# A change to a kernel

A Trainium2 kernel in raw Bass. Each change is traced through the code before it is run; then its result is given, and at the end why.

## The inputs

The reference program's inputs, by name, type and shape:

~~~text
x: float32 [64, 64, 128]
ctx_1024: float32 [64, 64, 128]
L0_xattn_Wq: float32 [128, 1024]
L0_xattn_Wk: float32 [128, 1024]
L0_xattn_Wv: float32 [128, 1024]
L0_xattn_Wo: float32 [1024, 128]
L0_ffn_scale: float32 [128]
L0_ffn_centroids: float32 [8, 128]
L0_ffn_up_w: float32 [8, 128, 512]
L0_ffn_down_w: float32 [8, 256, 128]
~~~

## The kernel

This version passes the check below. Parts that the changes do not touch are left out, as marked.

~~~python
from contextlib import ExitStack
import concourse.bass as bass
from concourse import mybir
F32 = mybir.dt.float32
F32R = mybir.dt.float32r
BF16 = mybir.dt.bfloat16
U32 = mybir.dt.uint32
I32 = mybir.dt.int32
ALU = mybir.AluOpType
ACT = mybir.ActivationFunctionType
AX_X = mybir.AxisListType.X
P = 128
D = 128
SEQ = 64
TOKENS = 4096
HEADS = 16
HD = 64
TILES = TOKENS // P
TPG = 4
GROUPS = TILES // TPG
GT = TPG * P
HALF = HEADS // 2 * SEQ
BLK = 32
NBLK = HEADS * SEQ // BLK
# ... lines 25 to 27 left out
EXPERTS = 8
HID = 256
ROW = 2 * D + 4
ID_AT = 2 * D
REGION = TOKENS + P
# ... lines 33 to 39 stand in the diff
    ctx_v = ctx.rearrange("(g t p) d -> g p t d", t=TPG, p=P)
    ctxt_v = ctx_t.rearrange("d (g n) -> g d n", g=GROUPS)
    table = nc.dram_tensor("sorted_rows", (EXPERTS * REGION + FT * P, ROW), F32)
    with ExitStack() as es:
        def sb(name, shape, dt=F32):
            return es.enter_context(nc.sbuf_tensor(name, shape, dt))
        def sem(name):
# ... lines 47 to 55 stand in the diff
        m_sb = sb("m_sb", [P, HEADS, D])
        upw = sb("upw", [P, EXPERTS * 2 * HID])
        downw = sb("downw", [P, EXPERTS * 2 * D])
        scale_b = sb("scale_b", [P, D])
        centT = sb("centT", [P, EXPERTS])
# ... lines 61 to 67 left out
        blk_r = sb("blk_r", [P, P], F32R)
# ... lines 69 to 76 left out
        ctxN = sb("ctxN", [P, 2, TPG, D])
# ... lines 78 to 84 left out
        gq = sb("gq", [P, 2, HEADS, GT])
        turned = sb("turned", [P, 2 * HALF])
        turned_p = sb("turned_p", [P, 2 * HALF])
# ... lines 88 to 91 left out
        max_rows = sb("max_rows", [P, 2, 2 * HALF], BF16)
        probs = sb("probs", [P, 2, 2 * HALF])
# ... lines 94 to 98 left out
        inv_rows = sb("inv_rows", [P, 2, 2 * HALF], F32R)
        ut = sb("ut", [P, 2, HEADS, P])
        weights = ut[:].rearrange("p a (b h) d -> p (a b) h d", b=2)
# ... lines 102 to 122 left out
        place = sb("place", [P, TPG, EXPERTS])
# ... lines 124 to 145 left out
        room = gq[:, 0].rearrange("p h n -> p (h n)")
# ... lines 147 to 161 left out
        xres_in = sem("xres_in")
        ctxT_in = sem("ctxT_in")
        ctxN_in = sem("ctxN_in")
# ... lines 165 to 180 left out
        xT_hi_out = sem("xT_hi_out")
        xT_lo_out = sem("xT_lo_out")
        g_ready = sem("g_ready")
        g_out = sem("g_out")
# ... lines 185 to 188 left out
        exp_done = sem("exp_done")
        inv_found = sem("inv_found")
        inv_spread = sem("inv_spread")
        inv_ready = sem("inv_ready")
        probs_ready = sem("probs_ready")
        u_ready = sem("u_ready")
        u_out = sem("u_out")
        y_ready = sem("y_ready")
        x2_done = sem("x2_done")
        xl_done = sem("xl_done")
        base_done = sem("base_done")
# ... lines 200 to 203 left out
        dots_taken = sem("dots_taken")
        onehot_done = sem("onehot_done")
        ranks_ready = sem("ranks_ready")
        ranks_taken = sem("ranks_taken")
# ... lines 208 to 218 left out
        act_done = sem("act_done")
        actT_ready = sem("actT_ready")
        actT_out = sem("actT_out")
        down_ready = sem("down_ready")
        fout_done = sem("fout_done")
# ... lines 224 to 230 stand in the diff
                    group(1 + k + 2 * i, (1 + k) % 2, True, True)
            group(GROUPS - 1, (GROUPS - 1) % 2, True, False)
        def ffn_pairs(eng, pair):
            for k in range(0, FB, 2):
                pair(k, k, 0, k)
            with eng.Fori(1, FT // FB) as i:
# ... lines 237 to 242 left out
        class Chain:
            def __init__(self, eng, sem):
                self.eng, self.sem, self.base, self.n = eng, sem, 0, 0
            def mark(self, ins):
                ins.then_inc(self.sem, 1)
                self.n += 1
            def wait(self):
                self.eng.wait_ge(self.sem, self.base + self.n)
            def then(self, ins):
                self.mark(ins)
                self.wait()
# ... lines 254 to 261 left out
        def _(sp):
# ... lines 263 to 268 left out
            sp.dma_start(ctxN[:, 0], ctx_v[0]).then_inc(ctxN_in, 16)
            sp.dma_start(xres[:, 0], x_v[0]).then_inc(xres_in, 16)
            sp.dma_start(scale_b[:], scale.to_broadcast([P, D])).then_inc(small_in, 16)
# ... lines 272 to 276 left out
            def group(g, par, has_prev, has_next):
                if not has_next:
# ... lines 279 to 282 left out
                if has_prev:
                    sp.wait_ge(x2_done, TPG * g)
                sp.dma_start(ctxT[:, 1 - par, :], ctxt_v[g + 1]).then_inc(ctxT_in, 16)
                sp.wait_ge(ctxN_in, 16 * (g + 1))
                sp.dma_start(ctxN[:, 1 - par], ctx_v[g + 1]).then_inc(ctxN_in, 16)
                sp.wait_ge(xres_in, 16 * (g + 1))
                sp.dma_start(xres[:, 1 - par], x_v[g + 1]).then_inc(xres_in, 16)
            groups(sp, group)
            sp.wait_ge(tiles_found, 1)
            sp.wait_ge(padded, 16 * EXPERTS)
            sp.wait_ge(scattered, 16 * (TILES + 1))
# ... lines 294 to 302 left out
        def _(pool):
# ... lines 304 to 311 left out
            seq.wait()
            seq.mark(nc.gpsimd.affine_select(out=ident[:], in_=ident[:], compare_op=ALU.not_equal, fill=1.0,
                                             base=0, pattern=[[-1, P]], channel_multiplier=1))
            for q in range(P // BLK):
                seq.then(nc.gpsimd.affine_select(out=id32f[:], in_=id32f[:], compare_op=ALU.not_equal, fill=1.0,
                                                 base=-BLK * q, pattern=[[-1, BLK]], channel_multiplier=1))
            for q in range(P // SEQ):
                seq.then(nc.gpsimd.memset(blk_f[q * SEQ:(q + 1) * SEQ, q * SEQ:(q + 1) * SEQ], 1.0))
            seq.mark(nc.gpsimd.iota(expert_m8[:], pattern=[[1, EXPERTS]], base=-EXPERTS, channel_multiplier=0,
                                    allow_small_or_imprecise_dtypes=True))
            seq.mark(nc.gpsimd.iota(region_of[:], pattern=[[REGION, EXPERTS]], base=0, channel_multiplier=0,
                                    allow_small_or_imprecise_dtypes=True))
            seq.mark(nc.gpsimd.iota(token_f[:], pattern=[[P, TPG]], base=0, channel_multiplier=1,
                                    allow_small_or_imprecise_dtypes=True))
            seq.mark(nc.gpsimd.iota(part_f[:], pattern=[[0, 1]], base=0, channel_multiplier=1,
                                    allow_small_or_imprecise_dtypes=True))
            seq.mark(nc.gpsimd.iota(tile_no[:], pattern=[[1, FT]], base=0, channel_multiplier=0,
                                    allow_small_or_imprecise_dtypes=True))
            seq.mark(nc.gpsimd.iota(pad_row[:, ID_AT:ID_AT + 1].bitcast(I32), pattern=[[0, 1]], base=NO_TOKEN,
                                    channel_multiplier=0))
            seq.mark(nc.gpsimd.memset(upto[:], 1.0))
            seq.mark(nc.gpsimd.memset(before_b[:], 1.0))
            seq.wait()
            seq.mark(nc.gpsimd.affine_select(out=upto[:], in_=upto[:], compare_op=ALU.is_ge, fill=0.0, base=0,
                                             pattern=[[1, EXPERTS], [-1, EXPERTS]], channel_multiplier=0))
            seq.mark(nc.gpsimd.affine_select(out=before_b[:], in_=before_b[:], compare_op=ALU.is_gt, fill=0.0,
                                             base=0, pattern=[[1, P]], channel_multiplier=-1))
            seq.wait()
            nc.gpsimd.memset(power[:], -0.5).then_inc(consts_made, 1)
            nc.gpsimd.memset(seen[:], 0.0).then_inc(consts_made, 1)
            pool.dma_start(table[EXPERTS * REGION:, :].rearrange("(t p) r -> p t r", p=P),
                           pad_row[:].unsqueeze(1).to_broadcast([P, FT, ROW])).then_inc(scattered, 16)
# ... lines 344 to 353 left out
            def spread_max(s, par):
                pool.wait_ge(max_found, 3 * (s + 1))
                if not (isinstance(s, int) and s < 2):
                    pool.wait_ge(shifted, s - 1)
                nc.gpsimd.tensor_tensor(
                    max_rows[:, par].rearrange("p (b j) -> p b j", j=BLK),
                    neg_max[:, par].unsqueeze(2).to_broadcast([P, NBLK, BLK]),
                    id32b[:].unsqueeze(1).to_broadcast([P, NBLK, BLK]), ALU.mult).then_inc(max_spread, 1)
# ... lines 362 to 368 stand in the diff
                    id32f[:].unsqueeze(1).to_broadcast([P, NBLK, BLK]), ALU.mult).then_inc(inv_spread, 1)
            def residual(g, par):
                pool.wait_ge(xl_done, TPG * (g + 1))
                nc.gpsimd.tensor_tensor(rows[:, par, :, D:2 * D], x2[:], xl[:], ALU.add).then_inc(base_done, 1)
                nc.gpsimd.tensor_copy(rows[:, par, :, ID_AT:ID_AT + 1].bitcast(U32),
                                      token_f[:].unsqueeze(2)).then_inc(base_done, 1)
                pool.wait_ge(base_done, 3 * g + 2)
                settle_p(0)
                nc.gpsimd.tensor_scalar(token_f[:], token_f[:], float(GT), None, ALU.add).then_inc(base_done, 1)
            def scatter(g, par):
                pool.wait_ge(place_done, g + 1)
                pool.wait_ge(xn_done, TPG * (g + 1))
                pool.wait_ge(base_done, 3 * (g + 1))
# ... lines 382 to 385 left out
                        in_=rows[:, par, t, :], in_offset=None).then_inc(scattered, 16)
            def group(g, par, has_prev, has_next):
                for t in range(TPG):
                    s = TPG * g + t
                    if t == 0 and has_next:
# ... lines 391 to 399 stand in the diff
                        scatter(g - 1, 1 - par)
            root_x(0)
            groups(pool, group)
            spread_inv(TILES - 1, 1)
            last = GROUPS - 1
# ... lines 405 to 427 left out
        def _(pe):
            mm = nc.tensor.matmul
            pe.wait_ge(weights_in, 64)
            for n, (left, right) in enumerate(((wqT, wkT), (wvT, wo_sb))):
                for q in range(HEADS // 4):
                    for h in (4 * q, 4 * q + 2, 4 * q + 1, 4 * q + 3):
                        r = HD * (h % 2)
                        b = banks[4 * n + 2 * (q % 2) + h % 2]
# ... lines 436 to 438 left out
                        last = mm(b[:, at:at + D], left[r:r + HD, h // 2, :], right[r:r + HD, h // 2, :],
# ... lines 440 to 444 left out
            mm(MISC[:, 0:EXPERTS], ones_f[:], cent_sq[:], start=True, stop=True).then_inc(norm_ready, 1)
            def turn_x(g):
                pe.wait_ge(ln1_done, TPG * (g + 1))
                for t in range(TPG):
                    last = nc.tensor.transpose(MISC[:, t * P:(t + 1) * P], xln[:, t, :], ident[:])
# ... lines 450 to 456 stand in the diff
                    for b in range(2):
                        last = mm(S_BANK[t % 2][half][b * SEQ:(b + 1) * SEQ, :],
                                  ctxT[:, par, t * P + b * SEQ:t * P + (b + 1) * SEQ],
                                  gq[:, par, 8 * half:8 * half + 8, t * P + b * SEQ:t * P + (b + 1) * SEQ],
                                  start=True, stop=True, skip_group_check=True)
                last.then_inc(scores_ready, 1)
            def shift(s, b):
                pe.wait_ge(max_spread, s + 1)
                for half in range(2):
# ... lines 466 to 492 stand in the diff
                    last = nc.tensor.transpose(MISC[:, t * P:(t + 1) * P], rows[:, par, t, 0:D], ident[:])
                last.then_inc(xnT_ready, 1)
            def dots(g):
                pe.wait_ge(xnT_out, g + 1)
                for t in range(TPG):
                    last = mm(MISC[:, t * EXPERTS:(t + 1) * EXPERTS], xnT[:, t * P:(t + 1) * P], centT[:],
                              start=True, stop=True)
                last.then_inc(dots_ready, 1)
            def ranks(g):
                pe.wait_ge(onehot_done, g + 1)
                n = TPG * EXPERTS
                mm(MISC[:, 0:n], before_b[:], onehot[:].rearrange("p t e -> p (t e)"), start=True, stop=False)
                mm(MISC[:, 0:n], ones_b[:], earlier[:].rearrange("p t e -> p (t e)"),
                   start=False, stop=True).then_inc(ranks_ready, 1)
            pe.wait_ge(norm_taken, 1)
            turn_x(0)
            pe.wait_ge(a_split, HEADS // 2)
# ... lines 510 to 598 stand in the diff
            pe.wait_ge(dots_taken, last + 1)
            ranks(last)
            pe.wait_ge(ranks_taken, last + 1)
            mm(MISC[:, 0:EXPERTS], ones_b[:], seen[:], start=True, stop=True).then_inc(counts_ready, 1)
            pe.wait_ge(tiles_found, 1)
            pe.wait_ge(ffn_in, 32)
            def pair(j, k, turn, static):
# ... lines 606 to 612 left out
                for n in range(2):
                    mm(UP_BANK[n][:, :], fxT[:, n * P:(n + 1) * P], upw[:, bass.ds(e[n] * (2 * HID), 2 * HID)],
# ... lines 615 to 621 left out
                for n in range(2):
# ... lines 623 to 625 left out
                    for c in range(2):
                        last = mm(DOWN_BANK[n][:, 0:D], actT[:, n, c * P:(c + 1) * P],
# ... lines 628 to 631 left out
        def _(sc):
            copy = nc.scalar.copy
            for n in range(2):
                for q in range(HEADS // 4):
                    sc.wait_ge(fold_ready, 4 * n + q + 1)
                    for r in range(2):
                        b = banks[4 * n + 2 * (q % 2) + r]
                        src = b[:, 0:2 * D].rearrange("p (k d) -> p k d", k=2)
                        if n == 0:
                            copy(a_hi[:, 4 * q + r:4 * q + r + 3:2, :], src).then_inc(a_split, 1)
                        else:
                            copy(m_sb[:, 4 * q + r:4 * q + r + 3:2, :], src).then_inc(m_copied, 1)
            def turned_x(g):
                sc.wait_ge(xT_ready, g + 1)
# ... lines 646 to 667 stand in the diff
            turned_x(0)
            for h in range(HEADS):
                queries_out(0, h, 0)
# ... lines 671 to 693 stand in the diff
                copy(fxT[:], TURN_BANK[:, 0:2 * P]).then_inc(fxT_out, 1)
                for n in range(2):
                    sc.wait_ge(up_ready, j + n + 1)
                    nc.scalar.activation(gate[:, n, :], UP_BANK[n][:, HID:2 * HID], ACT.Silu).then_inc(gated, 1)
                for n in range(2):
                    sc.wait_ge(actT_ready, j + n + 1)
                    copy(actT[:, n, :], ACT_BANK[n][:, 0:HID]).then_inc(actT_out, 1)
            ffn_pairs(sc, pair)
        @block.vector
        def _(dve):
# ... lines 704 to 708 left out
            seq.mark(v.tensor_copy(id32b[:], id32f[:]))
            seq.mark(v.tensor_copy(blk_b[:], blk_f[:]))
            seq.mark(v.tensor_copy(blk_r[:], blk_f[:]))
            seq.mark(v.tensor_copy(ones_b[:], ones_f[:]))
            seq.wait()
# ... lines 714 to 716 left out
            def statistics(src, stats, mv):
                for t in range(TPG):
                    seq.mark(v.bn_stats(stats[:, t, :], src[:, t, :]))
                seq.wait()
                settle_v()
                for t in range(TPG):
                    seq.mark(v.bn_aggr(mv[:, t, :], stats[:, t, :]))
                seq.wait()
# ... lines 725 to 728 left out
            def norm_x(g):
                dve.wait_ge(rstd1_done, g + 1)
                if not (isinstance(g, int) and g == 0):
# ... lines 732 to 735 left out
            def split_x(g):
                dve.wait_ge(xT_hi_out, g + 1)
                v.tensor_tensor(xT_lo[:], MISC[:], xT_hi[:].bitcast(F32), ALU.subtract).then_inc(xT_lo_out, 1)
            def across_halves(dst, src):
                for q in range(P // BLK):
                    seq.mark(v.tensor_copy(dst[q * BLK:(q + 1) * BLK, :], src[(q ^ 1) * BLK:((q ^ 1) + 1) * BLK, :]))
                seq.wait()
            def maxima(s, b):
                dve.wait_ge(scores_ready, s + 1)
                for half in range(2):
                    seq.mark(v.transpose(turned[:, half * HALF:(half + 1) * HALF], S_BANK[b][half][:]))
                seq.wait()
                seq.then(v.tensor_reduce(key_max[:], turned[:].rearrange("p (b k) -> p b k", k=BLK), AX_X, ALU.max))
                across_halves(key_max2, key_max)
                seq.then(v.tensor_tensor(top[:], key_max[:], key_max2[:], ALU.max))
                if not (isinstance(s, int) and s < 2):
                    dve.wait_ge(max_spread, s - 1)
                v.tensor_scalar(neg_max[:, b], top[:], -1.0, None, ALU.mult).then_inc(max_found, 1)
                dve.wait_ge(max_found, 3 * s + 1)
                for q in (1, 3):
                    r = slice(q * BLK, (q + 1) * BLK)
# ... lines 757 to 764 stand in the diff
                if not (isinstance(s, int) and s < 2):
                    dve.wait_ge(inv_spread, s - 1)
                seq.then(v.reciprocal(inv[:, b], total[:]))
                seq.then(v.tensor_copy(inv_hi[:], inv[:, b]))
                for q in (1, 3):
                    r = slice(q * BLK, (q + 1) * BLK)
# ... lines 771 to 787 stand in the diff
                statistics(x2, stats2, mv2)
                var = mv2[:, :, 1]
                seq.then(v.tensor_scalar(spread2[:, 0, :], var, LN_EPS, None, ALU.add))
                seq.then(v.reciprocal(var_inv[:], spread2[:, 0, :]))
                seq.then(v.tensor_tensor(var_inv[:], var, var_inv[:], ALU.mult))
                v.tensor_scalar(spread2[:, 1, :], var_inv[:], RMS_EPS, None, ALU.add).then_inc(spread2_done, 1)
            def norm_x2(g, par):
# ... lines 795 to 802 left out
                                           in1=scale_b[:], op0=ALU.mult, op1=ALU.mult).then_inc(xn_done, 1)
                dve.wait_ge(xn_done, TPG * (g + 1))
                for t in range(TPG):
                    seq.mark(v.tensor_tensor_reduce(square[:, t, :], rows[:, par, t, 0:D], rows[:, par, t, 0:D], 1.0, 0.0,
                                                    ALU.mult, ALU.add, norm2[:, t:t + 1]))
                seq.wait()
                seq.then(v.tensor_tensor(norms[:], norm2[:].unsqueeze(2).to_broadcast([P, TPG, EXPERTS]),
                                         cent_norm[:].unsqueeze(1).to_broadcast([P, TPG, EXPERTS]), ALU.add))
            def choose(g):
                def experts(ap):
                    return ap.unsqueeze(1).to_broadcast([P, TPG, EXPERTS])
                dve.wait_ge(dots_ready, g + 1)
                v.scalar_tensor_tensor(out=dist[:].rearrange("p t e -> p (t e)"), in0=MISC[:, 0:TPG * EXPERTS],
                                       scalar=-2.0, in1=norms[:].rearrange("p t e -> p (t e)"), op0=ALU.mult,
                                       op1=ALU.add).then_inc(dots_taken, 1)
                dve.wait_ge(dots_taken, g + 1)
                seq.then(v.tensor_reduce(least[:], dist[:], AX_X, ALU.min))
                seq.then(v.tensor_tensor(cand[:], dist[:], least[:].unsqueeze(2).to_broadcast([P, TPG, EXPERTS]),
                                         ALU.is_le))
                seq.then(v.tensor_tensor(cand[:], cand[:], experts(expert_m8[:]), ALU.mult))
                seq.then(v.tensor_reduce(chosen[:], cand[:], AX_X, ALU.min))
                seq.then(v.tensor_tensor(onehot[:], experts(expert_m8[:]),
                                         chosen[:].unsqueeze(2).to_broadcast([P, TPG, EXPERTS]), ALU.is_equal))
                seq.then(v.tensor_copy(earlier[:, 0, :], seen[:]))
                for t in range(1, TPG):
                    seq.then(v.tensor_tensor(earlier[:, t, :], earlier[:, t - 1, :], onehot[:, t - 1, :], ALU.add))
                v.tensor_tensor(seen[:], earlier[:, TPG - 1, :], onehot[:, TPG - 1, :],
                                ALU.add).then_inc(onehot_done, 1)
            def places(g, par):
                dve.wait_ge(ranks_ready, g + 1)
                v.tensor_tensor(place[:], MISC[:, 0:TPG * EXPERTS].rearrange("p (t e) -> p t e", e=EXPERTS),
                                region_of[:].unsqueeze(1).to_broadcast([P, TPG, EXPERTS]),
                                ALU.add).then_inc(ranks_taken, 1)
                dve.wait_ge(ranks_taken, g + 1)
                seq.then(v.tensor_tensor(place[:], place[:], onehot[:], ALU.mult))
                seq.then(v.tensor_reduce(place_f[:], place[:], AX_X, ALU.add))
                v.tensor_copy(place_u[:, par, :], place_f[:]).then_inc(place_done, 1)
            for q in range(HEADS // 4):
                dve.wait_ge(a_split, 2 * q + 2)
                for r in range(2):
                    b = banks[2 * (q % 2) + r]
                    v.tensor_tensor(a_lo[:, 4 * q + r:4 * q + r + 3:2, :],
                                    b[:, 0:2 * D].rearrange("p (k d) -> p k d", k=2),
                                    a_hi[:, 4 * q + r:4 * q + r + 3:2, :].bitcast(F32),
                                    ALU.subtract).then_inc(a_rest, 1)
            measure_x(0)
            norm_x(0)
# ... lines 850 to 884 stand in the diff
            with dve.Fori(0, LOOPS) as i:
                seq.loop(i, DVE_PER_TURN)
                for k in range(2):
                    group(1 + k + 2 * i, (1 + k) % 2, True, True)
# ... lines 889 to 900 stand in the diff
            places(last, last % 2)
            dve.wait_ge(counts_ready, 1)
            seq.then(v.tensor_copy(count[:], MISC[:, 0:EXPERTS]))
            seq.mark(v.tensor_tensor(pad_at[:], count[:], region_of[:], ALU.add))
            seq.then(v.tensor_scalar(count_i[:], count[:], float(P - 1), None, ALU.add))
            seq.mark(v.tensor_scalar(count_i[:], count_i[:], P.bit_length() - 1, None, ALU.logical_shift_right))
            seq.wait()
            v.tensor_scalar(pad_u[:], pad_at[:], part_f[:, 0:1], None, ALU.add).then_inc(pads_found, 1)
            seq.then(v.tensor_copy(ntile[:], count_i[:]))
            seq.then(v.tensor_tensor(upto[:], upto[:], ntile[:].unsqueeze(1).to_broadcast([P, EXPERTS, EXPERTS]),
                                     ALU.mult))
            seq.then(v.tensor_reduce(cumul[:], upto[:], AX_X, ALU.add))
            seq.then(v.tensor_tensor(done[:], tile_no[:].unsqueeze(2).to_broadcast([P, FT, EXPERTS]),
                                     cumul[:].unsqueeze(1).to_broadcast([P, FT, EXPERTS]), ALU.is_ge))
            seq.mark(v.tensor_reduce(tile_e[:], done[:], AX_X, ALU.add))
            seq.then(v.tensor_tensor(done_n[:], done[:], ntile[:].unsqueeze(1).to_broadcast([P, FT, EXPERTS]),
                                     ALU.mult))
            seq.then(v.tensor_reduce(tile_b[:], done_n[:], AX_X, ALU.add))
            seq.then(v.tensor_tensor(tile_b[:], tile_no[:], tile_b[:], ALU.subtract))
            seq.mark(v.tensor_scalar(tile_r[:], tile_e[:], float(REGION), None, ALU.mult))
            seq.then(v.tensor_scalar(tile_e[:], tile_e[:], float(EXPERTS - 1), None, ALU.min))
            seq.then(v.scalar_tensor_tensor(out=tile_r[:], in0=tile_b[:], scalar=float(P), in1=tile_r[:],
                                            op0=ALU.mult, op1=ALU.add))
            seq.mark(v.tensor_copy(t_expert[:], tile_e[:]))
            seq.then(v.tensor_copy(t_row[:], tile_r[:]))
            v.memset(spare_v[:], 0.0).then_inc(tiles_found, 1)
            def pair(j, k, turn, static):
                for n in range(2):
                    dve.wait_ge(gated, j + n + 1)
                    v.tensor_tensor(act[:, n, :], gate[:, n, :], UP_BANK[n][:, 0:HID], ALU.mult).then_inc(act_done, 1)
                for n in range(2):
                    dve.wait_ge(down_ready, j + n + 1)
# ... lines 933 to 939 stand in the diff
    from concourse import bacc
    from concourse.bass_utils import run_bass_kernel_spmd
    def lay(a):
        return np.ascontiguousarray(a)
# ... lines 944 to 963 left out
    return r.results[0]["out"].reshape(TOKENS // SEQ, SEQ, D)
~~~

## The check

Each version is built for the chip and then run in the instruction-level simulator with its race detector on. The run must end, and the outputs must be finite and agree with the reference within bounds. A version can fail by a data race, a semaphore race, a deadlock, NaN or inf, wrong values, a read of memory that it has not written, or a refusal by the build. The simulator fills memory that was never written with NaN and refuses most reads of bytes that still belong to an earlier tile.

## Change 1, to the kernel above

~~~diff
--- before.py
+++ after.py
@@ -33,7 +33,8 @@
 NO_TOKEN = 1 << 20
 FT = 40
 FB = 8
-HEADS_AT = {0: ([], []), 1: ([0, 1, 2], [3, 4, 5]), 2: ([6, 7, 8], [9, 10, 11]), 3: ([12], [13, 14, 15])}
+HEADS_AT = [[[], [], [], []], [[0], [1, 2], [3, 4], [5]], [[6], [7, 8], [9], [10]], [[11], [12, 13], [14], [15]]]
+MISC_HEADS = (1, 3, 5, 6, 8, 10, 11, 13, 15)
 LOOPS = (GROUPS - 2) // 2
 def xattn_ffn(nc, x, ctx, ctx_t, wq_t, wk_t, wv_t, wo, scale, cent_t, up_w, down_w, out):
     x_v = x.rearrange("(g t p) d -> g p t d", t=TPG, p=P)
@@ -47,9 +48,8 @@
             return es.enter_context(nc.semaphore(name))
         banks = [es.enter_context(nc.psum_tensor(f"bank{i}", [P, 512], F32)) for i in range(8)]
         S_BANK = [banks[0:2], banks[2:4]]
-        G_BANK = banks[4:6]
         Y_BANK, MISC = banks[4], banks[5]
-        U_BANK = banks[6:8]
+        U_BANK, R_BANK = banks[6], banks[7]
         TURN_BANK, UP_BANK, ACT_BANK, DOWN_BANK = banks[0], banks[2:4], banks[4:6], banks[6:8]
         a_hi = sb("a_hi", [P, HEADS, D], F32R)
         a_lo = sb("a_lo", [P, HEADS, D], F32R)
@@ -224,7 +224,9 @@
         settled = sem("settled")
         stored = [sem(f"out{k}_stored") for k in range(FB)]
         block = es.enter_context(nc.Block())
-        def groups(eng, group, per_group=None):
+        def g_bank(h):
+            return MISC if h in MISC_HEADS else Y_BANK
+        def groups(eng, group):
             group(0, 0, False, True)
             with eng.Fori(0, LOOPS) as i:
                 for k in range(2):
@@ -362,7 +364,7 @@
             def spread_inv(s, par):
                 pool.wait_ge(inv_found, 2 * (s + 1))
                 if not (isinstance(s, int) and s < 2):
-                    pool.wait_ge(inv_ready, s - 1)
+                    pool.wait_ge(inv_ready, 2 * (s - 1))
                 nc.gpsimd.tensor_tensor(
                     inv_rows[:, par].rearrange("p (b j) -> p b j", j=BLK),
                     inv[:, par].unsqueeze(2).to_broadcast([P, NBLK, BLK]),
@@ -391,9 +393,9 @@
                         root_x(g + 1)
                     if t == 2 and has_prev:
                         root_x2(g - 1)
-                    spread_max(s, t % 2)
                     if t >= 1 or has_prev:
                         spread_inv(s - 1, (t + 1) % 2)
+                    spread_max(s, t % 2)
                     if t == 2 and has_prev:
                         residual(g - 1, 1 - par)
                     if t == 3 and has_prev:
@@ -450,7 +452,7 @@
                 last.then_inc(xT_ready, 1)
             def queries(g, h, par):
                 for n, (a, b) in enumerate(((a_hi, xT_hi), (a_lo, xT_hi), (a_hi, xT_lo))):
-                    last = mm(G_BANK[h % 2][:, :], a[:, h, :], b[:], start=(n == 0), stop=(n == 2))
+                    last = mm(g_bank(h)[:, :], a[:, h, :], b[:], start=(n == 0), stop=(n == 2))
                 last.then_inc(g_ready, 1)
             def scores(s, t, par):
                 for half in range(2):
@@ -466,27 +468,28 @@
                     last = mm(S_BANK[b][half][:, :], blk_b[:], max_rows[:, b, half * HALF:(half + 1) * HALF],
                               start=False, stop=True, skip_group_check=True)
                 last.then_inc(shifted, 1)
-            def spread(s, b):
-                pe.wait_ge(inv_spread, s + 1)
-                for half in range(2):
-                    last = mm(S_BANK[b][half][:, :], blk_r[:], inv_rows[:, b, half * HALF:(half + 1) * HALF],
-                              start=True, stop=True)
-                last.then_inc(inv_ready, 1)
-            def values(s, t, par, b2):
-                pe.wait_ge(probs_ready, 2 * (s + 1))
-                for b in range(2):
-                    for half in range(2):
-                        n = 2 * b + half
-                        if not (isinstance(s, int) and s == 0 and n < 2):
-                            pe.wait_ge(u_out, 4 * s + n - 1)
-                        mm(U_BANK[half][:, :], ctxN[b * SEQ:(b + 1) * SEQ, par, t, :],
-                           probs[b * SEQ:(b + 1) * SEQ, b2, half * HALF:(half + 1) * HALF],
-                           start=True, stop=True).then_inc(u_ready, 1)
-            def project(s, b2):
-                pe.wait_ge(u_out, 4 * (s + 1))
-                for h in range(HEADS):
+            def spread(s, b, half):
+                if half == 0:
+                    pe.wait_ge(inv_spread, s + 1)
+                else:
+                    pe.wait_ge(probs_ready, 2 * s + 1)
+                mm(R_BANK[:, :], blk_r[:], inv_rows[:, b, half * HALF:(half + 1) * HALF],
+                   start=True, stop=True).then_inc(inv_ready, 1)
+            def values(s, t, par, b2, n):
+                half, b = n // 2, n % 2
+                if b == 0:
+                    pe.wait_ge(probs_ready, 2 * s + half + 1)
+                if n:
+                    pe.wait_ge(u_out, 4 * s + n)
+                mm(U_BANK[:, :], ctxN[b * SEQ:(b + 1) * SEQ, par, t, :],
+                   probs[b * SEQ:(b + 1) * SEQ, b2, half * HALF:(half + 1) * HALF],
+                   start=True, stop=True).then_inc(u_ready, 1)
+            def project(s, b2, half):
+                pe.wait_ge(u_out, 4 * s + 2 * (half + 1))
+                for h in range(HEADS // 2 * half, HEADS // 2 * (half + 1)):
                     last = mm(Y_BANK[:, 0:D], ut[:, b2, h, :], m_sb[:, h, :], start=(h == 0), stop=(h == HEADS - 1))
-                last.then_inc(y_ready, 1)
+                if half:
+                    last.then_inc(y_ready, 1)
             def turn_normed(g, par):
                 pe.wait_ge(xn_done, TPG * (g + 1))
                 for t in range(TPG):
@@ -510,89 +513,95 @@
             pe.wait_ge(xT_hi_out, 1)
             pe.wait_ge(xT_lo_out, 1)
             for h in range(HEADS):
-                if h >= 2:
-                    pe.wait_ge(g_out, h - 1)
+                before = [k for k in range(h) if g_bank(k) is g_bank(h)]
+                if before:
+                    pe.wait_ge(g_out, before[-1] + 1)
                 queries(0, h, 0)
             pe.wait_ge(ctxT_in, 16)
             pe.wait_ge(ctxN_in, 16)
+            def heads_at(g, par, has_prev, t, place):
+                for h in HEADS_AT[t][place]:
+                    bank = g_bank(h)
+                    if t == 1 and h == 0:
+                        pe.wait_ge(xT_hi_out, g + 2)
+                        pe.wait_ge(xT_lo_out, g + 2)
+                    before = [k for k in range(h) if g_bank(k) is bank]
+                    if bank is Y_BANK and not any(k in sum(HEADS_AT[t], []) for k in before):
+                        if t == 3 or has_prev:
+                            pe.wait_ge(x2_done, TPG * g + t - 2)
+                    if t == 3 and bank is MISC and h == HEADS_AT[t][0][0] and has_prev:
+                        pe.wait_ge(dots_taken, g)
+                    elif before:
+                        pe.wait_ge(g_out, HEADS * (g + 1) + before[-1] + 1)
+                    queries(g + 1, h, 1 - par)
+            def last_in(bank, t):
+                return max(h for h in sum(HEADS_AT[t], []) if g_bank(h) is bank)
             def group(g, par, has_prev, has_next):
                 for t in range(TPG):
                     s = TPG * g + t
-                    before, after = HEADS_AT[t] if has_next else ([], [])
-                    if t == 3 and has_prev:
-                        dots(g - 1)
                     if t == 0:
                         pe.wait_ge(g_out, HEADS * (g + 1))
                         pe.wait_ge(ctxT_in, 16 * (g + 1))
+                    if t == 3 and has_prev:
+                        dots(g - 1)
                     if t >= 2 or has_prev:
-                        pe.wait_ge(probs_ready, 2 * (s - 1))
+                        pe.wait_ge(exp_done, 2 * (s - 1))
                     scores(s, t, par)
+                    tv, pv = (t - 2, par) if t >= 2 else (t + 2, 1 - par)
+                    if t >= 2 or has_prev:
+                        spread(s - 2, t % 2, 0)
+                    if has_next:
+                        heads_at(g, par, has_prev, t, 0)
                     if t >= 1 or has_prev:
                         shift(s - 1, (t + 1) % 2)
-                    if t == 1 and has_next:
-                        pe.wait_ge(xT_hi_out, g + 2)
-                        pe.wait_ge(xT_lo_out, g + 2)
-                    for h in before:
-                        heads_out(g, t, h, before, has_prev)
-                        queries(g + 1, h, 1 - par)
-                    if t == 2 and not has_prev:
-                        pe.wait_ge(ctxN_in, 16)
+                    if t >= 2 or has_prev:
+                        spread(s - 2, t % 2, 1)
+                        if t == 2:
+                            pe.wait_ge(ctxN_in, 16 * (g + 1))
+                        values(s - 2, tv, pv, t % 2, 0)
+                    if has_next:
+                        heads_at(g, par, has_prev, t, 1)
+                    if t >= 2 or has_prev:
+                        values(s - 2, tv, pv, t % 2, 1)
+                    if has_next:
+                        heads_at(g, par, has_prev, t, 2)
+                    if t >= 2 or has_prev:
+                        values(s - 2, tv, pv, t % 2, 2)
+                        if has_next and HEADS_AT[t][0]:
+                            pe.wait_ge(g_out, HEADS * (g + 1) + last_in(Y_BANK, t) + 1)
+                        elif not (isinstance(g, int) and s <= 2):
+                            pe.wait_ge(x2_done, s - 2)
+                        project(s - 2, t % 2, 0)
+                        values(s - 2, tv, pv, t % 2, 3)
+                    if has_next:
+                        heads_at(g, par, has_prev, t, 3)
+                    if t == 0 and has_next:
+                        turn_x(g + 1)
+                    if t >= 2 or has_prev:
+                        project(s - 2, t % 2, 1)
                     if t == 2 and has_prev:
-                        pe.wait_ge(ctxN_in, 16 * (g + 1))
-                    if t >= 2:
-                        values(s - 2, t - 2, par, t % 2)
-                    elif has_prev:
-                        values(s - 2, t + 2, 1 - par, t % 2)
-                    for h in after:
-                        heads_out(g, t, h, before, has_prev)
-                        queries(g + 1, h, 1 - par)
-                    if t >= 1 or has_prev:
-                        spread(s - 1, (t + 1) % 2)
+                        if has_next:
+                            pe.wait_ge(g_out, HEADS * (g + 1) + last_in(MISC, t) + 1)
+                        turn_normed(g - 1, 1 - par)
                     if t == 3 and has_prev:
                         if has_next:
-                            pe.wait_ge(g_out, HEADS * (g + 2))
+                            pe.wait_ge(g_out, HEADS * (g + 1) + last_in(MISC, t) + 1)
                         else:
                             pe.wait_ge(dots_taken, g)
                         ranks(g - 1)
-                    if t >= 2 or has_prev:
-                        if before:
-                            pe.wait_ge(g_out, HEADS * (g + 1) + max(h for h in before + after if h % 2 == 0) + 1)
-                        if not (isinstance(g, int) and s <= 2):
-                            pe.wait_ge(x2_done, s - 2)
-                        project(s - 2, t % 2)
-                    if t == 0 and has_next:
-                        if has_prev:
-                            pe.wait_ge(g_out, HEADS * (g + 1))
-                        turn_x(g + 1)
-                    if t == 2 and has_prev:
-                        if has_next:
-                            pe.wait_ge(g_out, HEADS * (g + 1) + 12)
-                        else:
-                            pe.wait_ge(ranks_taken, g - 1)
-                        turn_normed(g - 1, 1 - par)
-            def heads_out(g, t, h, before, has_prev):
-                first = h in HEADS_AT[t][0][:2] if h % 2 == 0 else h == min(k for k in sum(HEADS_AT[t], []) if k % 2)
-                if not first:
-                    pe.wait_ge(g_out, HEADS * (g + 1) + h - 1)
-                elif h % 2 == 0:
-                    if t == 3 or has_prev:
-                        pe.wait_ge(x2_done, TPG * g + t - 2)
-                    pe.wait_ge(g_out, HEADS * (g + 1) + h - 1)
-                elif t == 2:
-                    pe.wait_ge(g_out, HEADS * (g + 1) + h - 1)
-                elif t == 3 and has_prev:
-                    pe.wait_ge(dots_taken, g)
             groups(pe, group)
-            s = TILES
             last = GROUPS - 1
-            shift(s - 1, 1)
-            values(s - 2, 2, last % 2, 0)
-            spread(s - 1, 1)
-            pe.wait_ge(x2_done, s - 2)
-            project(s - 2, 0)
-            values(s - 1, 3, last % 2, 1)
-            pe.wait_ge(x2_done, s - 1)
-            project(s - 1, 1)
+            for s in (TILES, TILES + 1):
+                spread(s - 2, s % 2, 0)
+                if s == TILES:
+                    shift(s - 1, 1)
+                spread(s - 2, s % 2, 1)
+                for n in range(3):
+                    values(s - 2, TPG + s - 2 - TILES, last % 2, s % 2, n)
+                pe.wait_ge(x2_done, s - 2)
+                project(s - 2, s % 2, 0)
+                values(s - 2, TPG + s - 2 - TILES, last % 2, s % 2, 3)
+                project(s - 2, s % 2, 1)
             pe.wait_ge(ranks_taken, last)
             turn_normed(last, last % 2)
             dots(last)
@@ -646,22 +655,19 @@
                 copy(xT_hi[:], MISC[:]).then_inc(xT_hi_out, 1)
             def queries_out(g, h, par):
                 sc.wait_ge(g_ready, HEADS * g + h + 1)
-                copy(gq[:, par, h, :], G_BANK[h % 2][:]).then_inc(g_out, 1)
+                copy(gq[:, par, h, :], g_bank(h)[:]).then_inc(g_out, 1)
             def exps(s, b):
                 sc.wait_ge(shifted, s + 1)
-                if not (isinstance(s, int) and s < 2):
-                    sc.wait_ge(u_ready, 4 * (s - 1))
                 for half in range(2):
                     nc.scalar.activation(probs[:, b, half * HALF:(half + 1) * HALF], S_BANK[b][half][:],
                                          ACT.Exp, scale=SCORE_SCALE).then_inc(exp_done, 1)
-            def values_out(s, b2):
-                if not (isinstance(s, int) and s < 2):
+            def values_out(s, b2, n):
+                half, b = n // 2, n % 2
+                if n == 0 and not (isinstance(s, int) and s < 2):
                     sc.wait_ge(y_ready, s - 1)
-                for b in range(2):
-                    for half in range(2):
-                        sc.wait_ge(u_ready, 4 * s + 2 * b + half + 1)
-                        copy(ut[:, b2, 8 * half:8 * half + 8, b * SEQ:(b + 1) * SEQ],
-                             U_BANK[half][:].rearrange("p (h q) -> p h q", q=SEQ)).then_inc(u_out, 1)
+                sc.wait_ge(u_ready, 4 * s + n + 1)
+                copy(ut[:, b2, 8 * half:8 * half + 8, b * SEQ:(b + 1) * SEQ],
+                     U_BANK[:].rearrange("p (h q) -> p h q", q=SEQ)).then_inc(u_out, 1)
             def normed_out(g):
                 sc.wait_ge(xnT_ready, g + 1)
                 copy(xnT[:], MISC[:]).then_inc(xnT_out, 1)
@@ -671,23 +677,32 @@
             def group(g, par, has_prev, has_next):
                 for t in range(TPG):
                     s = TPG * g + t
-                    before, after = HEADS_AT[t] if has_next else ([], [])
+                    valued = t >= 2 or has_prev
+                    def heads(place):
+                        for h in HEADS_AT[t][place] if has_next else []:
+                            queries_out(g + 1, h, 1 - par)
+                    heads(0)
                     if t >= 1 or has_prev:
                         exps(s - 1, (t + 1) % 2)
-                    for h in before:
-                        queries_out(g + 1, h, 1 - par)
-                    if t >= 2 or has_prev:
-                        values_out(s - 2, t % 2)
-                    for h in after:
-                        queries_out(g + 1, h, 1 - par)
+                    if valued:
+                        values_out(s - 2, t % 2, 0)
+                    heads(1)
+                    if valued:
+                        values_out(s - 2, t % 2, 1)
+                    heads(2)
+                    if valued:
+                        values_out(s - 2, t % 2, 2)
+                        values_out(s - 2, t % 2, 3)
+                    heads(3)
                     if t == 0 and has_next:
                         turned_x(g + 1)
                     if t == 2 and has_prev:
                         normed_out(g - 1)
             groups(sc, group)
             exps(TILES - 1, 1)
-            values_out(TILES - 2, 0)
-            values_out(TILES - 1, 1)
+            for s in (TILES - 2, TILES - 1):
+                for n in range(4):
+                    values_out(s, s % 2, n)
             normed_out(GROUPS - 1)
             def pair(j, k, turn, static):
                 sc.wait_ge(fxT_ready, FB // 2 * turn + k // 2 + 1)
@@ -757,8 +772,11 @@
                     v.scalar_tensor_tensor(out=neg_max[r, b], in0=top[r, :], scalar=-1.0, in1=neg_max[r, b],
                                            op0=ALU.mult, op1=ALU.subtract).then_inc(max_found, 1)
             def sums(s, b):
-                dve.wait_ge(exp_done, 2 * (s + 1))
-                seq.then(v.transpose(turned_p[:], probs[:, b, :]))
+                for half in range(2):
+                    dve.wait_ge(exp_done, 2 * s + half + 1)
+                    r = slice(half * HALF, (half + 1) * HALF)
+                    seq.mark(v.transpose(turned_p[:, r], probs[:, b, r]))
+                seq.wait()
                 seq.then(v.tensor_reduce(key_sum[:], turned_p[:].rearrange("p (b k) -> p b k", k=BLK), AX_X, ALU.add))
                 across_halves(key_sum2, key_sum)
                 seq.then(v.tensor_tensor(total[:], key_sum[:], key_sum2[:], ALU.add))
@@ -771,17 +789,17 @@
                     v.tensor_tensor(inv[r, b], inv[r, b], inv_hi[r, :].bitcast(F32),
                                     ALU.subtract).then_inc(inv_found, 1)
             def normalise(s, b):
-                dve.wait_ge(inv_ready, s + 1)
                 for half in range(2):
+                    dve.wait_ge(inv_ready, 2 * s + half + 1)
                     r = slice(half * HALF, (half + 1) * HALF)
-                    v.tensor_tensor(probs[:, b, r], probs[:, b, r], S_BANK[b][half][:],
+                    v.tensor_tensor(probs[:, b, r], probs[:, b, r], R_BANK[:],
                                     ALU.mult).then_inc(probs_ready, 1)
-            def add_residual(s, t, par):
+            def add_residual(s, g, t, par):
                 dve.wait_ge(y_ready, s + 1)
                 if t == 0:
                     if not (isinstance(s, int) and s == 0):
-                        dve.wait_ge(base_done, 3 * div4(s))
-                dve.wait_ge(xres_in, 16 * (div4(s - t) + 1))
+                        dve.wait_ge(base_done, 3 * g)
+                    dve.wait_ge(xres_in, 16 * (g + 1))
                 v.tensor_tensor(x2[:, t, :], Y_BANK[:, 0:D], xres[:, par, t, :], ALU.add).then_inc(x2_done, 1)
             def measure_x2(g):
                 dve.wait_ge(x2_done, TPG * (g + 1))
@@ -850,35 +868,30 @@
             dve.wait_ge(norm_ready, 1)
             v.tensor_copy(cent_norm[:], MISC[:, 0:EXPERTS]).then_inc(norm_taken, 1)
             split_x(0)
-            group_of = {}
-            def div4(s):
-                return group_of["g"] if True else s
             def group(g, par, has_prev, has_next):
                 for t in range(TPG):
                     s = TPG * g + t
+                    if t == 3:
+                        add_residual(s - 3, g, 0, par)
+                    elif has_prev:
+                        add_residual(s - 3, g - 1, t + 1, 1 - par)
                     if t == 1 and has_next:
                         split_x(g + 1)
-                    if t == 3:
-                        group_of["g"] = g
-                        add_residual(s - 3, 0, par)
-                    elif has_prev:
-                        group_of["g"] = g - 1
-                        add_residual(s - 3, t + 1, 1 - par)
-                    if t == 3 and has_prev:
-                        choose(g - 1)
+                    if t >= 2 or has_prev:
+                        normalise(s - 2, t % 2)
                     if t == 0 and has_next:
                         measure_x(g + 1)
                     if t == 2 and has_prev:
                         measure_x2(g - 1)
-                    maxima(s, t % 2)
+                    if t == 3 and has_prev:
+                        choose(g - 1)
+                    if t >= 1 or has_prev:
+                        sums(s - 1, (t + 1) % 2)
                     if t == 0 and has_next:
                         norm_x(g + 1)
-                    if t >= 1 or has_prev:
-                        sums(s - 1, (t + 1) % 2)
                     if t == 2 and has_prev:
                         norm_x2(g - 1, 1 - par)
-                    if t >= 1 or has_prev:
-                        normalise(s - 1, (t + 1) % 2)
+                    maxima(s, t % 2)
                     if t == 3 and has_prev:
                         places(g - 1, 1 - par)
             group(0, 0, False, True)
@@ -889,12 +902,12 @@
                 seq.end_loop(LOOPS)
             last = GROUPS - 1
             group(last, last % 2, True, False)
-            group_of["g"] = last
-            add_residual(TILES - 3, 1, last % 2)
+            add_residual(TILES - 3, last, 1, last % 2)
+            normalise(TILES - 2, 0)
             sums(TILES - 1, 1)
+            add_residual(TILES - 2, last, 2, last % 2)
             normalise(TILES - 1, 1)
-            add_residual(TILES - 2, 2, last % 2)
-            add_residual(TILES - 1, 3, last % 2)
+            add_residual(TILES - 1, last, 3, last % 2)
             measure_x2(last)
             norm_x2(last, last % 2)
             choose(last)
@@ -933,7 +946,7 @@
                     v.tensor_tensor(fout[:, k + n, :], DOWN_BANK[n][:, 0:D], frow[:, k + n, D:2 * D],
                                     ALU.add).then_inc(fout_done, 1)
             ffn_pairs(dve, pair)
-DVE_PER_TURN = 206
+DVE_PER_TURN = 214
 def kernel(x, ctx_1024, L0_xattn_Wq, L0_xattn_Wk, L0_xattn_Wv, L0_xattn_Wo, L0_ffn_scale, L0_ffn_centroids,
            L0_ffn_up_w, L0_ffn_down_w):
     import numpy as np
~~~

### Trace

1. The diff, hunk by hunk.
 - `HEADS_AT` gets four places per tile, with `MISC_HEADS` added.
 - Banks: Y is 4, MISC 5, `U_BANK` 6, `R_BANK` 7; `G_BANK` goes.
 - `g_bank(h)` is added.
 - `spread_inv` waits `inv_ready` at 2(s-1).
 - Pool runs `spread_inv(s-1)` before `spread_max(s)`.
 - PE: `queries`, `spread` by half, `values` by n, `project` by half, `heads_at`, a reordered `group`, and a new tail.
 - Scalar: `queries_out`, `exps` loses its `u_ready` wait, `values_out` by n, new order.
 - Vector: `sums` in two halves, `normalise` from `R_BANK`, `add_residual` takes g, new order and tail.
 - `DVE_PER_TURN` goes from 206 to 214.

2. The constant. `sums` had one `seq.then` for the transpose and now has two `seq.mark`s and one wait, so each call adds one increment. A turn has 2 groups of 4 tiles, hence 8 calls, and 206 + 8 = 214. The other Vector edits add no `seq` increment. It agrees.

3. Are the probs rewritten too early, now that `sc.wait_ge(u_ready, 4 * (s - 1))` is gone? In iteration s, Scalar runs `exps(s-1)` into the slot that `values(s-3)` read. In iteration s-1, Scalar ran `values_out(s-3, ..., 3)`, with `sc.wait_ge(u_ready, 4 * s + n + 1)`, here 4(s-3)+4. All four reads are over. For s = 3, `exps(2)` follows `values_out(0)` of iteration 2. Closed.

4. `R_BANK`. `spread(s-2, 0)` overwrites what `normalise(s-3)` half 1 reads. The previous iteration's `values(s-3, n=2)` waited `probs_ready` 2(s-3)+2, which is that read's increment. Half 1 waits `probs_ready` 2(s-2)+1, the read of half 0. The bank is ordered.

5. `U_BANK` and `ut`. n = 1, 2, 3 wait `u_out` 4s+n; n = 0 follows the previous tile's `project` half 1, which waited `u_out` 4s. Heads 0 to 7 need n = 0 and 1, and `project` half 0 waits 4s+2. A rewrite of `ut` waits `y_ready` s-1. Closed.

6. Does anything write Y between the two halves of `project`? Place 3 holds heads 5, 10 and 15, all in `MISC_HEADS`; `turn_x` writes MISC and `values` 3 writes bank 6. The first matmul in Y starts the group and the rest accumulate; the Trainium skill's PSUM page limits the clearing of written-bits to the same bank and quadrants. Nothing interferes.

7. The scores. `scores(s)` waits `exp_done` 2(s-1), so `exps(s-2)` has read that bank. `shift` accumulates there with no other start in between, since the spread now goes to bank 7. Closed.

8. In the last group, `turn_normed(last-1)` loses its `ranks_taken` wait. It still waits `xn_done` TPG·last, which comes from `norm_x2` on Vector. Vector itself waited `ranks_taken` inside `places(last-2)` beforehand. The wait is implied.

9. Pool order. `spread_inv(s-1)` needs `sums(s-1)`, which needs `exps(s-1)`, `shift(s-1)` and `max_spread` s. That last value came from `spread_max(s-1)` in the previous iteration. `spread_max(s)` then needs `maxima(s)`, after `sums(s-1)` on Vector. At t = 0 `root_x`, and at t = 2 `root_x2`, stand ahead of both on Pool and feed `norm_x` and `norm_x2`. No cycle here.

10. Head hand-offs. At t = 1, head 0 waits `xT_hi_out` and `xT_lo_out` g+2. `split_x` on Vector stands before `normalise`, so nothing that PE issues later is needed for it. The first Y head waits `x2_done` s-2, and that `add_residual(s-3)` is also first on Vector, fed by `project(s-3)` of the prior iteration. At t = 2, head 6 waits only for the copy of head 5. These clear.

11. t = 3 with `has_prev`: does head 11 wait for something queued on Vector behind work that PE has not issued? Take g = 1, s = 7. PE's order is `dots(0)`, `scores(7)`, `spread(5, 1, 0)`, `heads_at(..., 3, 0)`, `shift(6)`, `spread(5, 1, 1)`, `values`. `HEADS_AT[3][0]` is `[11]`, and 11 is in `MISC_HEADS`. The condition `t == 3 and bank is MISC and h == HEADS_AT[t][0][0] and has_prev` holds, so PE executes `pe.wait_ge(dots_taken, g)`, value 1.

12. Who raises `dots_taken` to 1? The increment stands in `choose(0)`, on the `scalar_tensor_tensor` that reads MISC. Vector's new order at g = 1, t = 3 is `add_residual(4, 1, 0, par)`, `normalise(5, 1)`, `choose(0)`, `sums(6)`, `maxima(7)`, `places(0)`. Group 0 has `has_prev` False and calls no `choose`, so the semaphore is 0 at this point.

13. Can Vector pass `normalise(5, 1)`? It loops over half with `dve.wait_ge(inv_ready, 2 * s + half + 1)`: 11, then 12. Tiles 0 to 4 gave 10 increments; `spread(5, 1, 0)` gives the eleventh. The twelfth is on `spread(5, 1, 1)`, behind head 11's wait in PE's program order. The printed `inv_ready` increment is the one in `spread`, so Vector stays at 12.

14. Could the wait be met otherwise? The wait sits on PE's stream before the later matmuls. The Trainium skill's TensorE page lets only LDWEIGHTS be pulled ahead; matmuls stay in program order. Vector's queue is strict FIFO by the same page, so `choose(0)` cannot pass `normalise(5, 1)`. PE waits for `dots_taken` 1, Vector for `inv_ready` 12, and each increment lies behind the other's wait. The old Vector code put `choose` before `normalise(s-1)`, so the cycle is new.

15. Is this point reached? Group 0 at t = 3 has `has_prev` False, so head 11 takes the `elif before` branch and waits for the copy of head 10. In group 1, t = 0 has no heads, and steps 9 and 10 clear t = 1 and t = 2. `dots(0)` needs `xnT_out` 1 from `normed_out(0)` at t = 2, which is issued. Execution gets to the cycle.

16. Weighing. The bank and buffer hand-offs of steps 3 to 8 are ordered, and no data race or unwritten read showed in them. The cycle of steps 11 to 14 does not depend on timing and falls in the first turn of the loop, group 1, tile 3. The forecast is that PE and Vector stop there for ever.

Verdict before the run: it deadlocks (chance of passing: 3 in 100).

### Result

The version deadlocked.

~~~text
DeadlockException: Deadlock detected!
simulate(): machine quiescent with 15 timeline(s) still parked — deadlock:
  Core 0: PE waits for DVE, DVE waits for PE.
  The program has branches, so an instruction said to be still to come may never run.
  Core 0: PE is stuck at I-1490 (Matmult, kernel.py:455): dots_taken (Sem146) is 0 and must be >= 1. DVE I-4109 (TensorScalarPtr, kernel.py:833) would add 1, but comes 1 instruction after I-4107, where DVE is stuck; 3 more instructions would add to it.
  Core 0: DVE is stuck at I-4107 (TensorTensor, kernel.py:795): inv_ready (Sem134) is 11 and must be >= 12. PE I-1223 (Matmult, kernel.py:476) adds 1 on each pass of its loo
~~~

## Trying a fix

Steps 11 to 14 found it. PE's I-1490 is head 11's wait for `dots_taken` 1; DVE's I-4107 is `normalise(5, 1)`, with `inv_ready` 11 of 12. `choose` needs only `dots`, issued earlier, so it belongs before `normalise`, keeping the new head placement.

~~~diff
--- before.py
+++ after.py
@@ -878,4 +878,6 @@
                     if t == 1 and has_next:
                         split_x(g + 1)
+                    if t == 3 and has_prev:
+                        choose(g - 1)
                     if t >= 2 or has_prev:
                         normalise(s - 2, t % 2)
@@ -884,6 +886,4 @@
                     if t == 2 and has_prev:
                         measure_x2(g - 1)
-                    if t == 3 and has_prev:
-                        choose(g - 1)
                     if t >= 1 or has_prev:
                         sums(s - 1, (t + 1) % 2)
~~~

`choose(g - 1)` now waits only for `dots_ready`, which PE raises at the start of tile 3, before head 11. `dots_taken` then releases PE, and `spread` half 1 releases `normalise`. The move keeps every call and increment, so 214 stands, and MISC is still read before head 11 overwrites it. The remaining risk is a second fault in the reordered stages, which the early stop hid; the printed hand-offs show none, so a pass is likely. Chance of passing: 86 in 100.

The patched version passed the check.

The pass confirms that `choose(g - 1)` ahead of `normalise(s - 2, t % 2)` cures the fault in the simulator (the patched version was not run on a chip), and that no second fault showed. The patch gives up the change's order at tile 3: `normalise` now also stands behind the rest of `choose`. Placing head 11 on PE after `spread(s - 2, t % 2, 1)` is another place to mend, untested.

## Why change 1 failed

The deciding rule is program order in the code: an increment cannot come while its engine is held at an earlier wait. The Trainium skill's TensorE page supports it, since matmuls stay in order and Vector is strict FIFO. Before the change, `choose(g - 1)` stood ahead of `normalise(s - 1, (t + 1) % 2)` on Vector, so its increment waited for no later PE spread. A chip would hang too (not run).

The trace in hindsight. The forecast was right. Steps 11 to 13 decided it, step 14 rules out reordering, and step 15 shows that the point is reached. The failing run confirms that execution got to g = 1, t = 3, so the findings of no hang in steps 9 and 10 hold up to that tile. It stopped too early to test the last group in step 8. The patched version ran to the end with the race detector on, so the hand-offs of steps 3 to 8 showed no fault there either, the last group included. The trace named no second fault, and none appeared.

To carry over. When a change moves producer work to either side of a bank hand-off wait, or reorders the consumer, list both engines' order for one middle iteration. Check that the increment which frees the bank does not stand behind a consumer wait for producer work issued after the hand-off.
